# A change to a kernel

A Trainium2 kernel in raw Bass. Each change is traced through the code before it is run; then its result is given, and at the end why.

## The inputs

From the reference program:

~~~python
kernel_name = 'mk_seq_preln_d1_jaxref_r8_8eafc3'
~~~

The reference program's inputs, by name, type and shape:

~~~text
L0_attn_x: float32 [8, 512, 128]
L0_attn_in_proj_w: float32 [256, 128]
L0_attn_conv_w: float32 [128, 8]
L0_attn_conv_b: float32 [128]
L0_attn_x_proj_w: float32 [40, 128]
L0_attn_dt_proj_w: float32 [128, 8]
L0_attn_dt_proj_b: float32 [128]
L0_attn_A_log: float32 [128, 16]
L0_attn_D_param: float32 [128]
L0_attn_out_proj_w: float32 [128, 128]
L0_attn_ln1_g: float32 [128]
L0_attn_ln1_b: float32 [128]
L0_attn_ln2_g: float32 [128]
L0_attn_ln2_b: float32 [128]
L0_attn_w1: float32 [512, 128]
L0_attn_b1: float32 [512]
L0_attn_w2: float32 [128, 512]
L0_attn_b2: float32 [128]
L0_ffn_router_w: float32 [128, 8]
L0_ffn_w1: float32 [8, 128, 256]
L0_ffn_w2: float32 [8, 256, 128]
~~~

## The kernel

This version passes the check below. Parts that the changes do not touch are left out, as marked.

~~~python
import concourse.bass as bass
from concourse import mybir
from contextlib import ExitStack
FP32 = mybir.dt.float32
FP32R = mybir.dt.float32r
BF16 = mybir.dt.bfloat16
ALU = mybir.AluOpType
ACT = mybir.ActivationFunctionType
AX = mybir.AxisListType
NB, T, D = 8, 512, 128
P = 128
NT = T // P
NS = 16
KC = 8
HF = 4
NE, FE = 8, 2
EPS_LN, EPS_TOP = 1e-5, 1e-9
EPS_PAIR = EPS_LN * EPS_LN / (1.0 + EPS_LN)
PAIR_GAIN = (1.0 + EPS_LN) ** -0.5
BCP = 96
BCR = 64
V_CONVB, V_DTB, V_D, V_G1, V_B1, V_G2, V_B2, V_FB, V_ALOG = 0, 1, 2, 3, 4, 5, 6, 7, 11
NV = V_ALOG + NS
R_H, R_B = 4, 3
UNITS = [(b, 0, T) for b in range(NB - 1)] + [(NB - 1, 0, T // 2), (NB - 1, T // 2, T // 2)]
NU = len(UNITS)
FIRST_ROUND, ROUNDS = -2, NU + 3
def length(b):
    return UNITS[b][2]
def blocks(b):
    return UNITS[b][2] // P
def goes_on(b):
    return b < NU and UNITS[b][1] > 0
NORMS, FRONT, SCAN, MIDDLE, EXPERT, TAIL = range(6)
def stages(i):
    out = []
    for b in (i + 2, i + 1, i, i - 1, i - 2, i - 3):
        if not 0 <= b < NU:
            b = None
        out.append(b)
    return out
def rounds(body):
    for i in range(FIRST_ROUND, ROUNDS):
        body(i)
def mamba_moe(nc, x, vecs, in_wT, conv_rows, xbc_wT, xdt_w, dt_wT, out_wT, w1T, w2T, b2, router_w,
              moe_w1, moe_w2, identity, select, tie_limit, out):
    ctx = ExitStack()
    with ctx:
        def sb(name, shape, dt=FP32):
            return ctx.enter_context(nc.sbuf_tensor(name, shape, dt))
        def sem(name):
            return ctx.enter_context(nc.semaphore(name))
        vec = sb("vec", [P, NV])
        inw = sb("inw", [P, 2 * D])
        convw = [sb(f"convw{k}", [P, KC, D], FP32R) for k in range(2)]
        zw = [sb(f"zw{k}", [P, D], FP32R) for k in range(2)]
        xbcw = sb("xbcw", [P, BCP])
        xdtw = sb("xdtw", [8, D])
        dtw = sb("dtw", [8, D])
        deltaw = sb("deltaw", [P, D])
        outw = sb("outw", [P, D])
        f1w = sb("f1w", [P, HF * P])
        f2w = sb("f2w", [P, HF, D])
        b2all = sb("b2all", [P, D])
        rw = sb("rw", [P, NE])
        rwp = [sb(f"rwp{k}", [P, NE], FP32R) for k in range(2)]
        m1wp = [sb(f"m1wp{k}", [P, NE, FE * P], FP32R) for k in range(2)]
        m2w = sb("m2w", [P, NE, FE, D])
        ident = sb("ident", [P, P])
        sel = sb("sel", [BCP, 2 * NS], BF16)
# ... lines 71 to 73 left out
        negA = sb("negA", [P, NS])
        neghalf = sb("neghalf", [P, 2, NT])
        gain1 = sb("gain1", [P, 1])
        xs = sb("xs", [P, NB * T])
        xa = sb("xa", [P, 4 * T])
        xc = sb("xc", [P, 2 * T])
# ... lines 80 to 82 left out
        bc = sb("bc", [BCR, 2 * T], FP32R)
        cw = sb("cw", [P, NB * NT * NE])
        stat = [sb(f"stat{k}", [P, NT, 6]) for k in range(4)]
        mv = [sb(f"mv{k}", [P, NT, 2]) for k in range(4)]
        vare = [sb(f"vare{k}", [P, 3 if k == 0 else 2, NT]) for k in range(4)]
        rstd = [sb(f"rstd{k}", [P, 2 if k == 0 else 1, NT]) for k in range(4)]
        shift = [sb(f"shift{k}", [P, 2 if k == 0 else 1, NT]) for k in range(4)]
        xn1 = sb("xn1", [P, T])
        xnT = [sb(f"xnT{k}", [P, KC - 1 + T], FP32R) for k in range(2)]
        crow = sb("crow", [2 * NS, T])
        reld = sb("reld", [P, T])
# ... lines 94 to 104 left out
        x3T = [sb(f"x3T{k}", [P, T], FP32R) for k in range(2)]
        rmax = sb("rmax", [P, NT])
        rlog = sb("rlog", [P, NT, NE])
        rexp = sb("rexp", [P, NT, NE])
        rsum = sb("rsum", [P, NT])
        pdif = sb("pdif", [P, NT, NE, NE])
        rank = sb("rank", [P, NT, NE])
        topp = sb("topp", [P, NT, NE])
        tsum = sb("tsum", [P, NT])
        tsafe = sb("tsafe", [P, NT])
        tinv = sb("tinv", [P, NT])
        hm = sb("hm", [P, 2 * FE, T])
        ym = sb("ym", [P, 2, T])
        convb = ym[:, :, :].rearrange("p a (k e) -> p (a k) e", e=D)
        convf = hm[:, 0:KC * D // T, :].rearrange("p a (k e) -> p (a k) e", e=D)
        m1w = hid[:, :, :].rearrange("p k (e f) -> p (k e) f", f=FE * P)
        def bank(name):
            return ctx.enter_context(nc.psum_tensor(name, [P, T], FP32))
# ... lines 123 to 131 left out
        gain1_done = sem("gain1_done")
        vare_done = [sem(f"vare_done{k}") for k in range(4)]
        rstd_done = [sem(f"rstd_done{k}") for k in range(4)]
        shift_done = [sem(f"shift_done{k}") for k in range(4)]
        norm_done = [sem(f"norm_done{k}") for k in range(4)]
        t1_mm, xnfull_done, xnhi_done, xnlo_done, conv_mm, xc_done = (
            sem("t1_mm"), sem("xnfull_done"), sem("xnhi_done"), sem("xnlo_done"), sem("conv_mm"), sem("xc_done"))
        convf_done, zw_split = sem("convf_done"), sem("zw_split")
        halohi_done, halolo_done = sem("halohi_done"), sem("halolo_done")
# ... lines 141 to 162 left out
        crows = nc.dram_tensor("crows", (2, NS, T), FP32, kind="Internal").ap()
        def of(t, b):
            at = b % (t.shape[1] // T) * T
            return t[:, at:at + length(b)]
        def xu(b):
            at = UNITS[b][0] * T + UNITS[b][1]
            return xs[:, at:at + length(b)]
        def wide(t, b):
            return t[:, 0:length(b)]
        def weights(b):
            at = b % NB * NT * NE
            return cw[:, at:at + blocks(b) * NE]
        def tok(ap, j):
            return ap[:, j * D:(j + 1) * D]
        def B_bank(b, n):
            return pBC[(b * NS + n) % R_B]
        def state_at(st, m):
            return (st[SCAN], m) if m < NS else (st[FRONT], m - NS)
        def slot_in(st, busy, idle):
            return busy if st[SCAN] is not None else idle
        FRONT_LOADS = 9
        BACK_LOADS = 7
        block = ctx.enter_context(nc.Block())
        xv = x.rearrange("b (j p) d -> p b j d", p=P)
        ov = out.rearrange("b (j p) d -> p b j d", p=P)
        xs4 = xs[:, :].rearrange("p (b j d) -> p b j d", b=NB, j=NT)
        @block.sync
        def _(sp):
# ... lines 191 to 193 left out
            sp.dma_start(inw[:, :], in_wT).then_inc(w_loaded, 16)
            sp.dma_start(convb, conv_rows.unsqueeze(0).broadcast_to([P, KC, D])).then_inc(w_loaded, 16)
            sp.dma_start(xbcw[:, :], xbc_wT).then_inc(w_loaded, 16)
            sp.dma_start(xdtw[:, :], xdt_w).then_inc(w_loaded, 16)
            sp.dma_start(dtw[:, :], dt_wT).then_inc(w_loaded, 16)
            sp.dma_start(sel[:, :], select).then_inc(w_loaded, 16)
            sp.dma_start(tie[:, :], tie_limit).then_inc(w_loaded, 16)
            sp.dma_start(xs4[:, 1:NB], xv[:, 1:NB]).then_inc(xr_loaded, 16)
            sp.dma_start(outw[:, :], out_wT).then_inc(wb_loaded, 16)
            sp.dma_start(f1w[:, :], w1T).then_inc(wb_loaded, 16)
            sp.dma_start(f2w[:, :, :], w2T).then_inc(wb_loaded, 16)
            sp.dma_start(b2all[:, :], b2.broadcast_to([P, D])).then_inc(wb_loaded, 16)
            sp.dma_start(rw[:, :], router_w).then_inc(wb_loaded, 16)
            sp.dma_start(m1w, moe_w1).then_inc(wb_loaded, 16)
            sp.dma_start(m2w[:, :, :, :], moe_w2).then_inc(wb_loaded, 16)
            for i in range(-1, ROUNDS):
                b = i + 1
                if b < NU:
# ... lines 212 to 216 left out
                    for q in range(4):
# ... lines 218 to 221 left out
                        sp.dma_start(hC[:, 4 * q:4 * q + 4, 0:length(b)],
                                     crows[b % 2:b % 2 + 1, 4 * q:4 * q + 4, 0:length(b)].broadcast_to([P, 4, length(b)])).then_inc(C_loaded[q], 16)
                b = i - 3
                if 0 <= b < NU:
                    sp.wait_ge(acc_done, b * NE + NE)
                    batch, j = UNITS[b][0], UNITS[b][1] // P
                    sp.dma_start(ov[:, batch, j:j + blocks(b)], xs4[:, batch, j:j + blocks(b)]).then_inc(stored, 16)
            sp.wait_ge(stored, 16 * NU)
        HIDDEN_AT = [2, 4, 6, 8, 10, 12, 14, 16]
        SILU_AT = [3, 5, 7, 9, 11, 13, 15, 17]
        OUT_AT = [5, 7, 9, 11, 13, 15, 17, 19]
        ACT_WEIGHS = (0, 2, 4, 6)
        WEIGH_AT = [6, 8, 10, 12, 14, 16, 18, 20]
        CONV_AT = (14, 14, 14, 15, 15, 16, 16, 16)
        FFN_AT = (12, 12, 13, 13)
        BANK = dict(t1=0, conv=0, bc=0, delta=0, z=0, h3=0, t3=1, router=1, out=1, t2=1, h0=1, h1=1, h2=1, ffn=1)
        def z_bank(st):
            return slot_in(st, BANK["z"], 1 - BANK["z"])
        def experts_at(slots, n, st):
            for e, slot in enumerate(slots):
                if slot < NS and slot == n and st[EXPERT] is not None:
                    yield st[EXPERT], e
                if slot >= NS and slot - NS == n and st[TAIL] is not None:
                    yield st[TAIL], e
        @block.tensor
        def _(pe):
# ... lines 248 to 255 left out
            def bank_of(st, k):
                return z_bank(st) if turns[k][0] == "z" else turns[k][3]
            def wait_bank(i, k):
                for back in range(1, 2 * len(turns)):
                    j = k - back
                    r = i if j >= 0 else i - 1
                    if r < FIRST_ROUND:
                        return
                    _, _, stage, _, read, per, nth = turns[j % len(turns)]
                    b = stages(r)[stage]
                    if bank_of(stages(r), j % len(turns)) == bank_of(stages(i), k) and b is not None:
                        pe.wait_ge(read, b * per + nth)
                        return
            def transposes(b, dst, src, done):
                for j in range(blocks(b)):
                    last = nc.tensor.transpose(tok(dst, j), tok(src, j), ident[:, :])
                last.then_inc(done, 1)
            pe.wait_ge(w_loaded, 16 * FRONT_LOADS)
            nc.tensor.matmul(pG[0][:, 0:D], xdtw[:, :], dtw[:, :], start=True, stop=True).then_inc(deltaw_mm, 1)
            pe.wait_ge(deltaw_done, 1)
            def product(st, name, b, part):
                pg = pG[z_bank(st) if name == "z" else BANK[name]]
                if name == "router":
                    pe.wait_ge(x3T_done, b + 1)
                    if b == 0:
                        pe.wait_ge(rw_split, 2)
                    for j in range(blocks(b)):
                        for k, (a, w) in enumerate(((0, 0), (0, 1), (1, 0))):
                            last = nc.tensor.matmul(pg[:, j * NE:(j + 1) * NE], x3T[a][:, j * P:(j + 1) * P],
                                                    rwp[w][:, :], start=(k == 0), stop=(k == 2))
                    last.then_inc(router_mm, 1)
                elif name == "out":
                    pe.wait_ge(yg_done, b + 1)
                    for j in range(blocks(b)):
                        last = nc.tensor.matmul(tok(pg, j), ysum[:, j * P:(j + 1) * P], outw[:, :], start=True, stop=True)
                    last.then_inc(out_mm, 1)
                elif name == "t1":
                    pe.wait_ge(norm_done[1], b + 1)
                    transposes(b, pg, xn1, t1_mm)
                elif name == "t2":
                    pe.wait_ge(norm_done[2], b + 1)
                    transposes(b, pg, xn2, t2_mm)
                elif name == "t3":
                    pe.wait_ge(norm_done[3], b + 1)
                    transposes(b, pg, xn2, t3_mm)
                elif name == "conv":
                    if part == 0:
                        pe.wait_ge(xnhi_done, b + 1)
                        if b == 0:
                            pe.wait_ge(convw_done, 2)
                    for k, (w, a) in enumerate(((0, 0), (1, 0), (0, 1))):
                        if part == 0 and k == 2:
                            pe.wait_ge(xnlo_done, b + 1)
                        last = nc.tensor.matmul(wide(pg, b), convw[w][:, part, :], xnT[a][:, part:part + length(b)],
                                                start=(part == 0 and k == 0), stop=(part == KC - 1 and k == 2))
                    if part == KC - 1:
                        last.then_inc(conv_mm, 1)
                elif name == "z":
                    if b == 0:
                        pe.wait_ge(zw_split, 2)
                    for k, (w, a) in enumerate(((0, 0), (1, 0), (0, 1))):
                        last = nc.tensor.matmul(wide(pg, b), zw[w][:, :], xnT[a][:, KC - 1:KC - 1 + length(b)], start=(k == 0), stop=(k == 2))
                    last.then_inc(z_mm, 1)
                elif name == "bc":
                    nc.tensor.matmul(pg[0:BCR, 0:length(b)], xbcw[:, 0:BCR], of(xc, b), start=True, stop=True).then_inc(bc_mm, 1)
                elif name == "delta":
                    pe.wait_ge(xc_done, b + 1)
                    nc.tensor.matmul(wide(pg, b), deltaw[:, :], of(xc, b), start=True, stop=True).then_inc(delta_mm, 1)
                elif name == "ffn":
                    if part >= blocks(b):
                        return
                    if part == 0:
                        pe.wait_ge(hid_done, HF * b + HF)
                    for k in range(HF):
                        last = nc.tensor.matmul(tok(pg, part), hid[:, k, part * P:(part + 1) * P], f2w[:, k, :],
                                                start=(k == 0), stop=(k == HF - 1))
                    if part == blocks(b) - 1:
                        last.then_inc(ffn_mm, 1)
                else:
                    k = int(name[1])
                    if k == 0:
                        pe.wait_ge(x2T_done, b + 1)
                    nc.tensor.matmul(wide(pg, b), f1w[:, k * P:(k + 1) * P], wide(x2T, b), start=True, stop=True).then_inc(hid_mm, 1)
            def broadcast(row, bank, b, done):
                nc.tensor.matmul(wide(bank, b), selr[:, row:row + 1].broadcast_to([BCR, P]), of(bc, b), start=True, stop=True).then_inc(done, 1)
            def broadcast_B(b, n):
                if n == 0:
                    pe.wait_ge(bc_done, b + 1)
                    if b == 0:
                        pe.wait_ge(selr_done, 1)
                if b * NS + n >= R_B:
                    pe.wait_ge(scan_done, b * NS + n - R_B + 1)
                broadcast(n, B_bank(b, n), b, B_mm)
            def expert_hidden(b, e):
                if e == 0:
                    pe.wait_ge(x3T_done, b + 1)
                    if b == 0:
                        pe.wait_ge(m1w_split, 2)
                for f in range(FE):
                    if b * NE + e >= 1:
                        pe.wait_ge(silu_done, b * NE * FE + e * FE + f - 1)
                    for k, (w, a) in enumerate(((0, 0), (1, 0), (0, 1))):
                        last = nc.tensor.matmul(wide(pH[f], b), m1wp[w][:, e, f * P:(f + 1) * P], wide(x3T[a], b),
                                                start=(k == 0), stop=(k == 2))
                    last.then_inc(ehid_mm, 1)
            def expert_out(b, e):
                pe.wait_ge(silu_done, b * NE * FE + e * FE + 2)
                if b * NE + e >= 1:
                    pe.wait_ge(ym_done, b * NE + e)
                for j in range(blocks(b)):
                    for f in range(FE):
                        last = nc.tensor.matmul(tok(pO, j), hm[:, (e % 2) * FE + f, j * P:(j + 1) * P], m2w[:, e, f, :],
                                                start=(f == 0), stop=(f == FE - 1))
                last.then_inc(eout_mm, 1)
            def experts(st, n):
                for b, e in experts_at(HIDDEN_AT, n, st):
                    expert_hidden(b, e)
                for b, e in experts_at(OUT_AT, n, st):
                    expert_out(b, e)
            def body(i):
                st = stages(i)
                if i == 1:
                    pe.wait_ge(wb_loaded, 16 * BACK_LOADS)
                for n in range(NS):
                    b, m = state_at(st, n + 2)
# ... lines 381 to 384 left out
                    for k, (name, slots, stage, *_) in enumerate(turns):
                        for part, slot in enumerate(slots):
                            b = st[stage] if slot < NS else st[stage + 1]
                            if slot % NS == n and b is not None:
                                if part == 0:
                                    wait_bank(i, k)
                                product(st, name, b, part)
                    if not (st[SCAN] is None and n == 2):
                        experts(st, n)
            rounds(body)
        @block.scalar
        def _(act):
# ... lines 397 to 401 left out
            DECAYS_AFTER = {13: (16, 17, 18)}
            def decays_before(i):
                if i == NU - 2:
                    return {4: (12, 13), 5: (14, 15), 14: (19, 20, 21), 15: (22, 23)}
                if i == NU - 1:
                    return {4: (8, 9, 10), 5: (11, 12), 10: (13, 14, 15)}
                return {4: (12, 13), 5: (14, 15), 14: (19, 20, 21, 22, 23), 15: (24, 25, 26, 27)}
            def decay(b, n):
                if n == 0:
                    act.wait_ge(delta_done, b + 1)
                    if b == 0:
                        act.wait_ge(negA_done, 1)
                if b >= 1:
                    act.wait_ge(scan_done, (b - 1) * NS + n + 1)
                nc.scalar.activation(dA[:, n, 0:length(b)], of(delta, b), ACT.Exp,
                                     scale=negA[:, n:n + 1]).then_inc(dA_done, 1)
            def normalise(k, b, dst, src):
                h, q = (0, k) if k < 2 else (k, 0)
                act.wait_ge(shift_done[h], b + 1)
                for j in range(blocks(b)):
                    last = nc.scalar.activation(tok(dst, j), tok(src, j), ACT.Identity,
                                                scale=rstd[h][:, q, j:j + 1], bias=shift[h][:, q, j:j + 1])
                last.then_inc(norm_done[k], 1)
            def weigh(b, e):
                act.wait_ge(eout_mm, b * NE + e + 1)
                if e == 0:
                    act.wait_ge(cw_done, b + 1)
                if b * NE + e >= 2:
                    act.wait_ge(acc_done, b * NE + e - 1)
                w = weights(b)
                for j in range(blocks(b)):
                    last = nc.scalar.activation(tok(ym[:, e % 2, :], j), tok(pO, j), ACT.Copy,
                                                scale=w[:, j * NE + e:j * NE + e + 1])
                last.then_inc(ym_done, 1)
            def body(i):
                st = stages(i)
                norms, front, middle, expert = st[NORMS], st[FRONT], st[MIDDLE], st[EXPERT]
                for n in range(NS):
                    if norms is not None and n == slot_in(st, 7, 11):
                        if norms >= 1:
                            act.wait_ge(xnhi_done, norms)
                            act.wait_ge(xnlo_done, norms)
                        normalise(1, norms, xn1, xu(norms))
                    if norms is not None and n == slot_in(st, 9, 11):
# ... lines 446 to 448 left out
                    if norms is not None and n == 12:
# ... lines 450 to 456 left out
                        else:
                            act.wait_ge(z_mm, norms)
                            act.wait_ge(conv_mm, norms)
                        act.wait_ge(xnfull_done, norms + 1)
                        if goes_on(norms):
                            at = length(norms - 1)
                            nc.scalar.activation(xnT[0][:, 0:KC - 1], xnT[0][:, at:at + KC - 1].bitcast(FP32), ACT.Copy).then_inc(halohi_done, 1)
                            act.wait_ge(halohi_done, sum(goes_on(k) for k in range(norms + 1)))
                        nc.scalar.activation(xnT[0][:, KC - 1:KC - 1 + length(norms)], wide(xn1, norms), ACT.Copy).then_inc(xnhi_done, 1)
                    if expert is not None and n == 1:
                        act.wait_ge(t3_mm, expert + 1)
# ... lines 468 to 470 left out
                    if front is not None and n == 2:
                        act.wait_ge(conv_mm, front + 1)
                        if front >= 2:
                            act.wait_ge(ysum_done, 2 * front - 3)
# ... lines 475 to 510 left out
                    if expert is not None and n == 5:
                        act.wait_ge(rlog_done, expert + 1)
                        nc.scalar.activation(rexp[:, 0:blocks(expert), :], rlog[:, 0:blocks(expert), :], ACT.Exp).then_inc(rexp_done, 1)
                    if middle is not None and n == 5:
                        if middle >= 1:
# ... lines 516 to 546 left out
        def _(dve):
            for part in xnT:
                nc.vector.memset(part[:, 0:KC - 1].bitcast(FP32), 0.0)
            nc.vector.memset(neghalf[:, :, :], -0.5).then_inc(consts_set, 1)
            def split(parts, whole, done):
                nc.vector.tensor_copy(parts[0], whole).then_inc(done, 1)
                dve.wait_ge(done, 1)
                nc.vector.tensor_tensor(parts[1], whole, parts[0].bitcast(FP32), ALU.subtract).then_inc(done, 1)
            def statistics(k, b, src):
                for j in range(blocks(b)):
                    last = nc.vector.bn_stats(stat[k][:, j, :], tok(src, j))
                last.then_inc(stats_done[k], 1)
            def gather(k, b):
                dve.wait_ge(stats_done[k], b + 1)
                if b >= 1:
                    dve.wait_ge(shift_done[k], b)
                for j in range(blocks(b)):
                    last = nc.vector.bn_aggr(mv[k][:, j, :], stat[k][:, j, :])
                last.then_inc(mv_done[k], 1)
            def drive(b, n):
                if n == 0:
                    dve.wait_ge(u_done, b + 1)
                dve.wait_ge(B_mm, b * NS + n + 1)
                nc.vector.tensor_tensor(wide(B_bank(b, n), b), of(u, b), wide(B_bank(b, n), b), ALU.mult).then_inc(dBx_done, 1)
            SUM_AT = 15
            def sum_pairs(b, q):
                a = 4 * q
                dve.wait_ge(hC_done, b * NS + 4 * q + 4)
                if q == 2:
                    dve.wait_ge(quad_added[1], 16 * (b + 1))
                nc.vector.tensor_tensor(hC[:, a:a + 2, 0:length(b)], hC[:, a:a + 2, 0:length(b)], hC[:, a + 2:a + 4, 0:length(b)], ALU.add).then_inc(quad_done, 1)
            def sum_quad(b, q):
                a = 4 * q
                dve.wait_ge(quad_done, 2 * b + q - 1)
                nc.vector.tensor_tensor(hC[:, a, 0:length(b)], hC[:, a, 0:length(b)], hC[:, a + 1, 0:length(b)], ALU.add).then_inc(quarter_done, 1)
            def sum_total(b, q):
                dve.wait_ge(quarter_done, 2 * b + q - 1)
                if q == 2:
                    if b >= 1:
                        dve.wait_ge(out_mm, b)
                    nc.vector.scalar_tensor_tensor(out=wide(ysum, b), in0=of(xc, b), scalar=vec[:, V_D:V_D + 1],
                                                   in1=hC[:, 4 * q, 0:length(b)], op0=ALU.mult, op1=ALU.add).then_inc(ysum_done, 1)
                else:
                    dve.wait_ge(ysum_done, 2 * b + q - 2)
                    nc.vector.tensor_tensor(wide(ysum, b), wide(ysum, b), hC[:, 4 * q, 0:length(b)],
                                            ALU.add).then_inc(ysum_done, 1)
            def router_head(b):
                dve.wait_ge(router_mm, b + 1)
                nt = blocks(b)
                logits = pG[BANK["router"]][:, 0:nt * NE].rearrange("p (j e) -> p j e", j=nt)
                nc.vector.tensor_reduce(rmax[:, 0:nt], logits, AX.X, ALU.max).then_inc(rchain, 1)
                dve.wait_ge(rchain, R_CHAIN * b + 1)
                nc.vector.tensor_tensor(rlog[:, 0:nt, :], logits, rmax[:, 0:nt].unsqueeze(2).broadcast_to([P, nt, NE]),
                                        ALU.subtract).then_inc(rlog_done, 1)
            def router_tail(b):
                count = [1]
                nt = blocks(b)
                def link(op):
                    count[0] += 1
                    op.then_inc(rchain, 1)
                    dve.wait_ge(rchain, R_CHAIN * b + count[0])
                def over_experts(t):
                    return t[:, 0:nt].unsqueeze(2).broadcast_to([P, nt, NE])
                dve.wait_ge(rexp_done, b + 1)
                link(nc.vector.tensor_tensor(pdif[:, 0:nt, :, :], rexp[:, 0:nt, :].unsqueeze(2).broadcast_to([P, nt, NE, NE]),
                                             rexp[:, 0:nt, :].unsqueeze(3).broadcast_to([P, nt, NE, NE]), ALU.subtract))
                before = pdif[:, 0:nt, :, :].rearrange("p t e j -> p t (e j)")
                link(nc.vector.tensor_tensor(before, before,
                                             tie[:, :].unsqueeze(1).broadcast_to([P, nt, NE * NE]), ALU.is_ge))
                nc.vector.tensor_reduce(rsum[:, 0:nt], rexp[:, 0:nt, :], AX.X, ALU.add)
                link(nc.vector.tensor_reduce(rank[:, 0:nt, :], pdif[:, 0:nt, :, :],
                                             AX.X, ALU.add))
                link(nc.vector.scalar_tensor_tensor(out=topp[:, 0:nt, :], in0=rank[:, 0:nt, :], scalar=2.0, in1=rexp[:, 0:nt, :],
                                                    op0=ALU.is_lt, op1=ALU.mult))
                link(nc.vector.tensor_reduce(tsum[:, 0:nt], topp[:, 0:nt, :], AX.X, ALU.add))
                link(nc.vector.scalar_tensor_tensor(out=tsafe[:, 0:nt], in0=rsum[:, 0:nt], scalar=EPS_TOP, in1=tsum[:, 0:nt],
                                                    op0=ALU.mult, op1=ALU.max))
                link(nc.vector.reciprocal(tinv[:, 0:nt], tsafe[:, 0:nt]))
                assert count[0] == R_CHAIN
                nc.vector.tensor_tensor(weights(b).rearrange("p (j e) -> p j e", j=nt), topp[:, 0:nt, :],
                                        over_experts(tinv), ALU.mult).then_inc(cw_done, 1)
            def weigh(b, e):
                dve.wait_ge(eout_mm, b * NE + e + 1)
                if e == 0:
                    dve.wait_ge(cw_done, b + 1)
                if b * NE + e >= 2:
                    dve.wait_ge(acc_done, b * NE + e - 1)
                nt = blocks(b)
                w = weights(b).rearrange("p (j e) -> p j e", j=nt)[:, :, e:e + 1].broadcast_to([P, nt, D])
                nc.vector.tensor_tensor(ym[:, e % 2, 0:length(b)].rearrange("p (j d) -> p j d", j=nt),
                                        wide(pO, b).rearrange("p (j d) -> p j d", j=nt), w, ALU.mult).then_inc(ym_done, 1)
            def body(i):
                st = stages(i)
                norms, front, scan, middle, expert = st[:TAIL]
                for n in range(NS):
# ... lines 642 to 651 left out
                    if scan is not None:
                        dve.wait_ge(dBx_done, scan * NS + n + 1)
                        dve.wait_ge(dA_done, scan * NS + n + 1)
                        if NS * scan + n >= R_H:
                            dve.wait_ge(hC_done, scan * NS + n - R_H + 1)
                        if goes_on(scan):
                            dve.wait_ge(hC_done, (scan - 1) * NS + n + 1)
                        nc.vector.tensor_tensor_scan(hs[:, n % R_H, 0:length(scan)], dA[:, n, 0:length(scan)],
                                                     wide(B_bank(scan, n), scan),
                                                     carry[:, n:n + 1] if goes_on(scan) else 0.0,
                                                     ALU.mult, ALU.add).then_inc(scan_done, 1)
                    if middle is not None and n == 3:
                        gather(2, middle)
# ... lines 665 to 670 left out
                        nc.vector.tensor_tensor(low, pG[BANK["bc"]][2 * NS:BCR, 0:length(front)], low.bitcast(FP32),
                                                ALU.subtract).then_inc(bc_done, 1)
                    for b, e in experts_at(WEIGH_AT, n, st):
                        if e not in ACT_WEIGHS:
                            weigh(b, e)
                    if n == 0 and middle is not None:
                        sum_quad(middle, 2)
                        sum_total(middle, 2)
                        sum_pairs(middle, 3)
                        sum_quad(middle, 3)
                        sum_total(middle, 3)
                    if n == 1 and expert is not None:
                        dve.wait_ge(x3hi_done, expert + 1)
                        nc.vector.tensor_tensor(wide(x3T[1], expert), wide(pG[BANK["t3"]], expert), wide(x3T[0], expert).bitcast(FP32),
                                                ALU.subtract).then_inc(x3T_done, 1)
                    if n == 2 and middle is not None:
                        dve.wait_ge(out_mm, middle + 1)
                        if middle >= 1:
                            dve.wait_ge(xx_done, middle)
                            dve.wait_ge(norm_done[2], middle)
                        nc.vector.tensor_tensor(wide(x1, middle), of(xa, middle), wide(pG[BANK["out"]], middle), ALU.add).then_inc(x1_done, 1)
                    if n == 4:
                        if expert is not None:
                            router_head(expert)
                    if n == slot_in(st, 9, 5) and front is not None:
                        dve.wait_ge(onepd_done, front + 1)
                        dve.wait_ge(lnd_done, front + 1)
                        nc.vector.scalar_tensor_tensor(out=wide(lnd, front), in0=of(delta, front), scalar=-1.0, in1=wide(lnd, front),
                                                       op0=ALU.add, op1=ALU.subtract).then_inc(g_done, 1)
                        dve.wait_ge(g_done, front + 1)
                        dve.wait_ge(limit_done, front + 1)
                        nc.vector.scalar_tensor_tensor(out=wide(lnd, front), in0=wide(lnd, front), scalar=0.0, in1=of(u, front),
                                                       op0=ALU.max, op1=ALU.min).then_inc(glim_done, 1)
                    if n == 3 and norms is not None:
                        if i == FIRST_ROUND:
                            dve.wait_ge(x0_loaded, 16)
                        if i == FIRST_ROUND + 1:
                            dve.wait_ge(xr_loaded, 16)
                        statistics(0, norms, xu(norms))
                    if i == FIRST_ROUND + 1 and n == 12:
                        dve.wait_ge(expA_done, 1)
                        nc.vector.tensor_scalar(negA[:, :], expA[:, :], -1.0, None, ALU.mult).then_inc(negA_done, 1)
                        dve.wait_ge(wb_loaded, 16 * BACK_LOADS)
                        split([w[:, :] for w in rwp], rw[:, :], rw_split)
                        split([w[:, :, :] for w in m1wp], m1w, m1w_split)
                    if i == FIRST_ROUND and n == 6:
                        dve.wait_ge(w_loaded, 16 * FRONT_LOADS)
                        nc.vector.tensor_scalar(gain1[:, :], vec[:, V_G1:V_G1 + 1], PAIR_GAIN, None,
                                                ALU.mult).then_inc(gain1_done, 1)
                        dve.wait_ge(convf_done, 1)
                        split([w[:, :, :] for w in convw], convf, convw_done)
                        split([w[:, :] for w in zw], inw[:, D:2 * D], zw_split)
                    if n == 14 and middle is not None:
                        dve.wait_ge(ffn_mm, middle + 1)
                        dve.wait_ge(xx_done, middle + 1)
                        nc.vector.tensor_tensor(xu(middle), xu(middle), wide(pG[BANK["ffn"]], middle), ALU.add).then_inc(res_done, 1)
                        dve.wait_ge(res_done, middle + 1)
                        statistics(3, middle, xu(middle))
                    if scan is not None and n == SUM_AT:
                        sum_pairs(scan, 2)
            rounds(body)
        @block.gpsimd
        def _(pool):
            pool.wait_ge(consts_set, 1)
            def invert(k, b):
                pool.wait_ge(mv_done[k], b + 1)
                if b >= 1:
                    pool.wait_ge(norm_done[k], b)
                    if k == 0:
                        pool.wait_ge(norm_done[1], b)
                eps = (EPS_LN, EPS_PAIR) if k == 0 else (EPS_LN,)
                for q, e in enumerate(eps):
                    nc.gpsimd.tensor_scalar(vare[k][:, q, :], mv[k][:, :, 1], e, 1.0, ALU.add, ALU.mult)
                nc.gpsimd.tensor_scalar(vare[k][:, len(eps), :], mv[k][:, :, 0], -1.0, 0.0, ALU.mult, ALU.add).then_inc(vare_done[k], 1)
                pool.wait_ge(vare_done[k], b + 1)
                nc.gpsimd.tensor_tensor(rstd[k][:, :, :], vare[k][:, 0:len(eps), :], neghalf[:, 0:len(eps), :], ALU.pow).then_inc(rstd_done[k], 1)
                pool.wait_ge(rstd_done[k], b + 1)
                nc.gpsimd.tensor_tensor(shift[k][:, :, :], rstd[k][:, :, :],
                                        vare[k][:, len(eps), :].unsqueeze(1).broadcast_to([P, len(eps), NT]),
                                        ALU.mult).then_inc(shift_done[k], 1)
            def add_expert(b, e):
                pool.wait_ge(ym_done, b * NE + e + 1)
                if b * NE + e >= 1:
                    pool.wait_ge(acc_done, b * NE + e)
                nc.gpsimd.tensor_tensor(xu(b), xu(b), ym[:, e % 2, 0:length(b)], ALU.add).then_inc(acc_done, 1)
            def body(i):
                st = stages(i)
                norms, front, scan, middle = st[NORMS], st[FRONT], st[SCAN], st[MIDDLE]
                for n in range(NS):
                    if scan is not None:
                        pool.wait_ge(scan_done, scan * NS + n + 1)
                        if n % 4 == 0:
                            pool.wait_ge(C_loaded[n // 4], 16 * (scan + 1))
                        if goes_on(scan + 1):
                            nc.gpsimd.tensor_copy(carry[:, n:n + 1], hs[:, n % R_H, length(scan) - 1:length(scan)])
                        nc.gpsimd.tensor_tensor(hC[:, n, 0:length(scan)], hs[:, n % R_H, 0:length(scan)], hC[:, n, 0:length(scan)],
                                                ALU.mult).then_inc(hC_done, 1)
                        if n in (8, 12):
                            k = n // 4 - 2
                            pool.wait_ge(hC_done, scan * NS + n)
                            if k == 1:
                                pool.wait_ge(quad_added[0], 16 * (scan + 1))
                            nc.gpsimd.dma_start(hC[:, n - 4:n, 0:length(scan)], hC[:, n - 8:n - 4, 0:length(scan)],
                                                accum_op=ALU.add).then_inc(quad_added[k], 16)
                    if n == 0 and middle is not None:
                        pool.wait_ge(ysum_done, 2 * middle + 2)
                        nc.gpsimd.tensor_tensor(wide(ysum, middle), wide(ysum, middle), of(zs, middle), ALU.mult).then_inc(yg_done, 1)
                    if n == 4 and middle is not None:
                        pool.wait_ge(xb_done, middle + 1)
                        nc.gpsimd.tensor_tensor(xu(middle), xu(middle), wide(x1, middle), ALU.add).then_inc(xx_done, 1)
                    if n == 11 and front is not None:
                        pool.wait_ge(norm_done[0], front + 1)
                        pool.wait_ge(norm_done[1], front + 1)
                        if front == 0:
                            pool.wait_ge(wb_loaded, 16 * BACK_LOADS)
                        whole = xu(front).rearrange("p (j d) -> p j d", j=blocks(front))
                        nc.gpsimd.tensor_tensor(whole, whole, b2all[:, :].unsqueeze(1).broadcast_to([P, blocks(front), D]),
                                                ALU.add).then_inc(xb_done, 1)
                    if n == 3 and middle is not None:
                        invert(2, middle)
                    if n == 4 and norms is not None:
                        invert(0, norms)
                        if i == FIRST_ROUND:
                            pool.wait_ge(w_loaded, 16 * FRONT_LOADS)
                            nc.gpsimd.tensor_tensor(convf, inw[:, 0:D].unsqueeze(1).broadcast_to([P, KC, D]),
                                                    convb, ALU.mult).then_inc(convf_done, 1)
                    if n == slot_in(st, 7, 5) and front is not None:
                        pool.wait_ge(expd_done, front + 1)
                        nc.gpsimd.tensor_tensor(of(u, front), wide(expd, front), wide(expd, front), ALU.mult).then_inc(limit_done, 1)
                        nc.gpsimd.tensor_tensor(wide(reld, front), wide(reld, front), wide(expd, front), ALU.add).then_inc(relu_e_done, 1)
                    if n == slot_in(st, 10, 5) and front is not None:
                        pool.wait_ge(glim_done, front + 1)
                        pool.wait_ge(relu_e_done, front + 1)
                        nc.gpsimd.tensor_tensor(of(delta, front), wide(reld, front), wide(lnd, front), ALU.subtract).then_inc(delta_done, 1)
                        pool.wait_ge(delta_done, front + 1)
                        nc.gpsimd.tensor_tensor(of(u, front), of(delta, front), of(xc, front), ALU.mult).then_inc(u_done, 1)
                    if n == 15 and middle is not None:
                        invert(3, middle)
                    for b, e in experts_at(WEIGH_AT, n, st):
                        add_expert(b, e)
                    if n == 12 and norms is not None:
                        pool.wait_ge(xnhi_done, norms + 1)
                        if goes_on(norms):
                            at = length(norms - 1)
                            nc.gpsimd.tensor_copy(xnT[1][:, 0:KC - 1], xnT[1][:, at:at + KC - 1].bitcast(FP32)).then_inc(halolo_done, 1)
                            pool.wait_ge(halolo_done, sum(goes_on(k) for k in range(norms + 1)))
                        top = KC - 1 + length(norms)
                        nc.gpsimd.tensor_tensor(xnT[1][:, KC - 1:top], wide(xn1, norms), xnT[0][:, KC - 1:top].bitcast(FP32),
                                                ALU.subtract).then_inc(xnlo_done, 1)
            rounds(body)
R_CHAIN = 8
def kernel(**inputs):
    import numpy as np
    import ml_dtypes
    import concourse.bacc as bacc
    from concourse.bass_utils import run_bass_kernel_spmd
    a = {k: np.asarray(v) for k, v in inputs.items()}
    g = lambda name: a["L0_attn_" + name]
    columns = [g("conv_b"), g("dt_proj_b"), g("D_param"), g("ln1_g"), g("ln1_b"), g("ln2_g"), g("ln2_b")]
    columns += list(g("b1").reshape(HF, P))
    xp = g("x_proj_w")
    arrays = dict(
        x=g("x"),
        vecs=np.concatenate([np.stack(columns, axis=1), g("A_log")], axis=1),
        in_wT=g("in_proj_w").T,
        conv_rows=g("conv_w").T,
        xbc_wT=np.concatenate([xp[8:40]] * 3, axis=0).T,
        xdt_w=xp[0:8],
        dt_wT=g("dt_proj_w").T,
        out_wT=g("out_proj_w").T,
        w1T=g("w1").T,
        w2T=g("w2").T.reshape(HF, P, D).transpose(1, 0, 2),
        b2=g("b2").reshape(1, D),
        router_w=a["L0_ffn_router_w"],
        moe_w1=a["L0_ffn_w1"].transpose(1, 0, 2),
        moe_w2=a["L0_ffn_w2"].reshape(NE, FE, P, D).transpose(2, 0, 1, 3),
        identity=np.eye(P, dtype=np.float32),
        select=(np.arange(BCP)[:, None] % 32 == np.arange(32)[None, :]).astype(ml_dtypes.bfloat16),
        tie_limit=np.broadcast_to(np.where(np.arange(NE)[None, :] < np.arange(NE)[:, None], np.float32(0),
                                           np.finfo(np.float32).tiny).reshape(1, NE * NE), (P, NE * NE)),
    )
    arrays = {k: np.ascontiguousarray(v) for k, v in arrays.items()}
    nc = bacc.Bacc("TRN2", target_bir_lowering=False, num_devices=1)
    args = [nc.dram_tensor(f"in_{k}", v.shape, mybir.dt.from_np(v.dtype), kind="ExternalInput").ap()
            for k, v in arrays.items()]
    out = nc.dram_tensor("out_0", (NB, T, D), FP32, kind="ExternalOutput").ap()
    mamba_moe(nc, *args, out)
    r = run_bass_kernel_spmd(nc, [{f"in_{k}": v for k, v in arrays.items()}], core_ids=[0])
    return r.results[0]["out_0"]
~~~

## The check

Each version is built for the chip and then run in the instruction-level simulator with its race detector on. The run must end, and the outputs must be finite and agree with the reference within bounds. A version can fail by a data race, a semaphore race, a deadlock, NaN or inf, wrong values, a read of memory that it has not written, or a refusal by the build. The simulator fills memory that was never written with NaN and refuses most reads of bytes that still belong to an earlier tile.

## Change 1, to the kernel above

~~~diff
--- before.py
+++ after.py
@@ -22,7 +22,8 @@
 V_CONVB, V_DTB, V_D, V_G1, V_B1, V_G2, V_B2, V_FB, V_ALOG = 0, 1, 2, 3, 4, 5, 6, 7, 11
 NV = V_ALOG + NS
 R_H, R_B = 4, 3
-UNITS = [(b, 0, T) for b in range(NB - 1)] + [(NB - 1, 0, T // 2), (NB - 1, T // 2, T // 2)]
+UNITS = ([(0, 0, T // 2), (0, T // 2, T // 2)] + [(b, 0, T) for b in range(1, NB - 1)]
+         + [(NB - 1, 0, T // 2), (NB - 1, T // 2, T // 2)])
 NU = len(UNITS)
 FIRST_ROUND, ROUNDS = -2, NU + 3
 def length(b):
@@ -31,6 +32,8 @@
     return UNITS[b][2] // P
 def goes_on(b):
     return b < NU and UNITS[b][1] > 0
+def starts_over(b):
+    return b >= 1 and goes_on(b - 1) and not goes_on(b)
 NORMS, FRONT, SCAN, MIDDLE, EXPERT, TAIL = range(6)
 def stages(i):
     out = []
@@ -301,6 +304,8 @@
                 elif name == "conv":
                     if part == 0:
                         pe.wait_ge(xnhi_done, b + 1)
+                        if starts_over(b):
+                            pe.wait_ge(xnlo_done, b + 1)
                         if b == 0:
                             pe.wait_ge(convw_done, 2)
                     for k, (w, a) in enumerate(((0, 0), (1, 0), (0, 1))):
@@ -704,7 +709,7 @@
                     if n == 3 and norms is not None:
                         if i == FIRST_ROUND:
                             dve.wait_ge(x0_loaded, 16)
-                        if i == FIRST_ROUND + 1:
+                        if UNITS[norms][0] == 1:
                             dve.wait_ge(xr_loaded, 16)
                         statistics(0, norms, xu(norms))
                     if i == FIRST_ROUND + 1 and n == 12:
@@ -814,6 +819,10 @@
                             at = length(norms - 1)
                             nc.gpsimd.tensor_copy(xnT[1][:, 0:KC - 1], xnT[1][:, at:at + KC - 1].bitcast(FP32)).then_inc(halolo_done, 1)
                             pool.wait_ge(halolo_done, sum(goes_on(k) for k in range(norms + 1)))
+                        if starts_over(norms):
+                            pool.wait_ge(conv_mm, norms)
+                            for part in xnT:
+                                nc.gpsimd.memset(part[:, 0:KC - 1].bitcast(FP32), 0.0)
                         top = KC - 1 + length(norms)
                         nc.gpsimd.tensor_tensor(xnT[1][:, KC - 1:top], wide(xn1, norms), xnT[0][:, KC - 1:top].bitcast(FP32),
                                                 ALU.subtract).then_inc(xnlo_done, 1)
~~~

### Trace

1. The hunks, in order.
   - `UNITS`: batch 0 is split in two, so the units are (0,0,256), (0,256,256), batches 1 to 6 whole, (7,0,256), (7,256,256). NU goes 9 → 10 and ROUNDS 12 → 13. This touches every use of `length`, `blocks`, `xu`, `weights`, `goes_on`.
   - `starts_over(b)`: new predicate, no memory.
   - PE "conv", part 0: added wait on `xnlo_done`.
   - DVE statistics: the `xr_loaded` wait moves from round -1 to the unit whose batch is 1.
   - Pool n == 12: added wait on `conv_mm` and two memsets of `xnT[k][:, 0:7]`.

2. `starts_over` by hand. b=0 is false. b=1 has `goes_on(0)` false. b=2 has `goes_on(1)` true and `goes_on(2)` false, so it is true. For b=3 to 9, `goes_on(b-1)` is false: unit 8 is (7,0,256) and offset 0 does not go on, and unit 9 has only unit 8 before it. Only unit 2 takes the new branches.

3. Halo of unit 1. `at = length(0)` = 256. ACT copies `xnT[0][:, 256:263]` to columns 0:7 after `conv_mm` >= 1, and Pool does the same for `xnT[1]`. Unit 0 wrote columns 7:263 of both, so the sources exist. The wait value `sum(goes_on(k) for k in range(2))` is 1; for unit 9 it is 2, after two increments. This closes.

4. Halo of unit 2. Could the memset destroy columns that unit 1's convolution still reads? Pool first executes `pool.wait_ge(conv_mm, norms)` with norms=2, and `conv_mm` is incremented by the last matmul of part 7. Unit 1's convolution is then complete. The z product reads only from column 7 up. Closed by that wait.

5. Is the memset ordered before unit 2's convolution? It carries no increment; the next Pool instruction carries `then_inc(xnlo_done, 1)`. The Trainium skill's GPSIMD page has each core start instruction N+1 only as it finishes its share of N, and completion needs all eight cores, so the later completion covers the memsets. PE now waits `xnlo_done` >= 3 before k=0, the first read of `xnT[0]`. The subtraction reads and writes from column 7, disjoint from the memset. The operand is an FP32 bitcast in SBUF, legal for Pool.

6. Does the earlier wait close a cycle? Pool at round 0, n=12 needs scan 12 of unit 0, whose B row PE broadcasts ahead with `state_at(st, n + 2)`, and `conv_mm` >= 2. CONV_AT ends at slot 16, which is n=0 of the following round. PE already waited on the same `xnlo_done` value at part 0, k=2, so moving it two matmuls forward adds no outside dependency. No cycle.

7. The moved load wait. At round -1 norms=1 reads `xs` columns 256:512, batch 0. `xr_loaded` covers `xs4[:, 1:NB]`. At round 0 norms=2 has batch 1 and waits `xr_loaded` >= 16 before `statistics(0, 2, ...)`. The other batches follow in DVE order. The load of batch 0 is in left-out lines, and the same DVE wait on `x0_loaded` guards it. Closed.

8. Scan carry. At scan=0 `goes_on(1)` holds, so Pool copies `hs[:, n % 4, 255:256]` into `carry[:, n]` before the multiply that increments `hC_done`. DVE at scan=1 waits `hC_done` >= n+1 before reading `carry[:, n:n+1]`. Unit 8 rewrites `carry` only after its `scan_done`, later on DVE than unit 1's scans. Good.

9. Index wraps. `weights(8)` and `weights(9)` reuse slots 0 and 1 (`b % 8`). Units 0 and 1 were weighed eight rounds earlier, and the `acc_done` chain lies between. `crows` and `xc` use modulus 2 as for any unit. `decays_before` is keyed on NU-2 and NU-1, now 8 and 9, which are still the last two half units. Stores select blocks `j:j + blocks(b)`: blocks 0:2, then 2:4 of batch 0. All of these hold.

10. The first unit is now short. Which instruction ignores `blocks(b)`? `statistics(0, 0, ...)` loops `for j in range(blocks(b))`, j=0,1. `gather` likewise writes `mv[k][:, j, :]` for j=0,1 only. `mv[0]` has shape [P, 4, 2]; for unit 0 blocks 2 and 3 are left unwritten.

11. The reader is Pool's `invert(0, 0)` at round -2, n=4, after `mv_done[0]` >= 1: `nc.gpsimd.tensor_scalar(vare[k][:, q, :], mv[k][:, :, 1], e, 1.0, ...)`. The slice `[:, :, 1]` spans all NT=4 blocks. Is there some earlier writer of `mv[0][:, 2:4, :]`? DVE's opening memsets cover `xnT` halos and `neghalf` only; Pool opens with a wait alone; `gather` is the only printed writer. Lines 642 to 651 (partly left out: DVE body) hold no printed fill of `mv`. In the old version unit 0 had four blocks, so all of `mv` was written before any half unit at the end, which then read stale but written data. That cover is gone.

12. Consequence: columns 2 and 3 of `mv[0]` still hold the NaN fill. `vare`, then `rstd` through `ALU.pow` and `shift` carry it. `normalise` uses only j < 2, so the output would not show it; the defect is the read itself and the NaN in intermediates. The same happens for k=1's pair inside `rstd[0]`, and for `mv[2]`, `mv[3]` when unit 0 reaches MIDDLE at round 1.

13. Do other full-width reads exist? Router code uses `0:nt`, `rexp` uses `0:blocks(expert)`, and wide tensors use `wide` or `of`. `neghalf` is fully set. Only `invert` reads past the unit.

14. Forecast: the halo reset, carry and load waits hold together. The first fault met is certain on every schedule: Pool's first `tensor_scalar` in round -2 reads `mv[0][:, 2:4, 1]`, which nothing has written. It should be reported as a read of unwritten memory; a report as NaN on the way is the nearest alternative, and a pass is possible only if unused NaN columns go unnoticed.

Verdict before the run: it reads memory that it has not written, or goes out of bounds (chance of passing: 10 in 100).

### Result

The version read memory that it had not written, or went out of bounds.

~~~text
RuntimeError: Attempt to read data for sbuf tensor mv0 (id: 46) accessed memory that's partially uninitialized
~~~

## Trying a fix

Step 11 found this fault: the tensor `mv0` in the message is `mv[0]`, and "partially uninitialized" matches its unwritten blocks 2 and 3. A repair has to bound every block axis in `invert` by `blocks(b)`; a fill would only hide reads that are not needed.

~~~diff
--- before.py
+++ after.py
@@ -745,12 +745,13 @@
                         pool.wait_ge(norm_done[1], b)
                 eps = (EPS_LN, EPS_PAIR) if k == 0 else (EPS_LN,)
+                nt = blocks(b)
                 for q, e in enumerate(eps):
-                    nc.gpsimd.tensor_scalar(vare[k][:, q, :], mv[k][:, :, 1], e, 1.0, ALU.add, ALU.mult)
-                nc.gpsimd.tensor_scalar(vare[k][:, len(eps), :], mv[k][:, :, 0], -1.0, 0.0, ALU.mult, ALU.add).then_inc(vare_done[k], 1)
+                    nc.gpsimd.tensor_scalar(vare[k][:, q, 0:nt], mv[k][:, 0:nt, 1], e, 1.0, ALU.add, ALU.mult)
+                nc.gpsimd.tensor_scalar(vare[k][:, len(eps), 0:nt], mv[k][:, 0:nt, 0], -1.0, 0.0, ALU.mult, ALU.add).then_inc(vare_done[k], 1)
                 pool.wait_ge(vare_done[k], b + 1)
-                nc.gpsimd.tensor_tensor(rstd[k][:, :, :], vare[k][:, 0:len(eps), :], neghalf[:, 0:len(eps), :], ALU.pow).then_inc(rstd_done[k], 1)
+                nc.gpsimd.tensor_tensor(rstd[k][:, :, 0:nt], vare[k][:, 0:len(eps), 0:nt], neghalf[:, 0:len(eps), 0:nt], ALU.pow).then_inc(rstd_done[k], 1)
                 pool.wait_ge(rstd_done[k], b + 1)
-                nc.gpsimd.tensor_tensor(shift[k][:, :, :], rstd[k][:, :, :],
-                                        vare[k][:, len(eps), :].unsqueeze(1).broadcast_to([P, len(eps), NT]),
+                nc.gpsimd.tensor_tensor(shift[k][:, :, 0:nt], rstd[k][:, :, 0:nt],
+                                        vare[k][:, len(eps), 0:nt].unsqueeze(1).broadcast_to([P, len(eps), nt]),
                                         ALU.mult).then_inc(shift_done[k], 1)
             def add_expert(b, e):
~~~

`gather` writes exactly the blocks that `invert` will now read, and `normalise` uses no others, for k = 0, 2 and 3 alike. Instruction counts and semaphore increments stay the same, so no wait changes. The remaining risk is a second fault that the early stop hid: a full-width read in a left-out line, or a race around the halo memsets. The printed waits order those memsets on both sides, so a pass is likely. Chance of passing: 82 in 100.

The patched version passed the check.

The pass confirms the bound in `invert` and shows that no further fault was hidden in the simulator; the patched version was not run on a chip. The patch cures the fault: the unwritten blocks are no longer read, no wait or increment changes, and it gives up no part of the change. The slices for k = 2 and 3 were never tested apart from k = 0. The printed code shows no other place to mend.

## Why change 1 failed

The rule comes from the check: a read of memory that was never written can fail a version, even where its result is not used, as Pool's `tensor_scalar` read of `mv[0]` does here. The same full-width lines stand in the kernel that passed. There the first unit had four blocks and filled every column, so the half units at the end read old but written values.

On a chip the extra columns would hold leftover bytes. The operations are per column, and `normalise` takes only `j` below `blocks(b)`; a whole unit refills all four columns first. By the printed code only the checker objects (not run).

The trace in hindsight. The forecast was right. Steps 10 and 11 decided it, and both hold. Step 12's passage of NaN into `vare`, `rstd` and `shift` was not run, since the failing run stopped at the read of `mv0`. Its further reads of `mv[2]` and `mv[3]` at round 1 are absent from the patched version, whose `0:nt` slices serve every k. Step 6 leaned on the unprinted `turns` table, and step 11 on unprinted DVE lines; the message settles the latter for `mv0`. The pass of the patched version, with the halo, carry and load waits unchanged, supports steps 3 to 9 in the simulator only.

To carry over. When a change makes the first unit of a reused buffer shorter, compare each producer's loop bound with the slice its consumer reads: a full-width read may have been safe only because the first unit used to fill the whole buffer.
